# A change to a kernel

A Trainium2 kernel in Tile for eight cores. Each change is traced through the code before it is run; then its result is given, and at the end why.

## The inputs

From the reference program:

~~~python
kernel_name = 'mk_seq_preln_d2_jaxref_r8_7c849b'
~~~

The reference program's inputs, by name, type and shape, before any split over the cores:

~~~text
L0_attn_x: bfloat16 [2, 1024, 512]
L0_attn_Wq: bfloat16 [512, 512]
L0_attn_Wk: bfloat16 [512, 128]
L0_attn_Wv: bfloat16 [512, 128]
L0_attn_Wo: bfloat16 [512, 512]
L0_ffn_kernel: bfloat16 [512, 512]
L0_ffn_bias: bfloat16 [512]
L1_attn_qkv_w: bfloat16 [12288, 512]
L1_attn_out_w: bfloat16 [512, 4096]
L1_attn_gate_w: bfloat16 [4096, 512]
L1_attn_norm_w: bfloat16 [4096]
L1_ffn_W: bfloat16 [512, 512]
L1_ffn_b: bfloat16 [512]
L1_ffn_A: bfloat16 [64, 512]
L1_ffn_B: bfloat16 [512, 64]
L1_ffn_gate_w: bfloat16 [4, 512]
L1_ffn_gate_b: bfloat16 [4]
~~~

## The kernel

This version passes the check below.

~~~python
import numpy as np
import ml_dtypes
from concourse import mybir
import concourse.bass as bass
F32 = mybir.dt.float32
I32 = mybir.dt.int32
ET = mybir.EngineType
BF = mybir.dt.bfloat16
ACT = mybir.ActivationFunctionType
ALU = mybir.AluOpType
AX = mybir.AxisListType
G8 = [list(range(8))]
ALLC = ("core_a", "core_b", "hbm")
def input_shard_spec():
    return {
        "L0_attn_Wq": (None, ALLC),
        "L0_attn_Wk": (None, ALLC),
        "L0_attn_Wv": (None, ALLC),
        "L1_attn_qkv_w": (ALLC, None),
        "L1_attn_gate_w": (ALLC, None),
        "L1_attn_out_w": (None, ALLC),
        "L1_attn_norm_w": (ALLC,),
    }
def _bf(a):
    return np.ascontiguousarray(a.astype(np.float32)).astype(ml_dtypes.bfloat16)
def _tables():
    inv = 1.0 / 10000.0 ** (np.arange(0, 16, 2, dtype=np.float64) / 16)
    ang = np.arange(1024)[None, :] * inv[:, None]
    cos16 = np.repeat(np.cos(ang), 2, axis=0)
    sin16 = np.repeat(np.sin(ang), 2, axis=0)
    rope = np.stack(
        [np.concatenate([cos16, sin16], 0), np.concatenate([cos16, cos16], 0), np.concatenate([sin16, sin16], 0)], 1
    )
    rope = np.tile(rope, (4, 1, 1))
    base = 1.0 / 2.0 ** (8.0 / 32)
    factor = 1.0 - 1 / (32 - 1 + 1e-05) + 1e-05
    slope = base ** (np.arange(32) + 1.0) * factor
    i = np.arange(128)
    diff = i[None, :] - i[:, None]
    dm = np.where(diff[:, None, :] >= 0, np.exp(-slope[None, :, None] * np.maximum(diff, 0)[:, None, :]), 0.0)
    dm = dm.reshape(128, 8, 4, 128).transpose(1, 0, 2, 3)
    qd = np.exp(-slope[:, None] * (i + 1.0)).reshape(8, 1, 4, 128)
    qd = np.broadcast_to(qd, (8, 128, 4, 128))
    kd = np.exp(-slope[:, None] * (127.0 - i)).reshape(8, 4, 128).transpose(0, 2, 1)
    bd = np.broadcast_to(np.exp(-slope * 128).reshape(8, 1, 4), (8, 128, 4))
    sm = np.concatenate([kd, bd], 2)
    tri = (diff >= 0).astype(np.float64)
    return (
        _bf(rope),
        _bf(np.stack([dm, qd], 2)),
        np.ascontiguousarray(sm.astype(np.float32)),
        _bf(np.concatenate([np.eye(128), tri], 1)),
    )
def kernel(tc, ins, outs):
    nc = tc.nc
    out = outs[0]
    rope_np, dec_np, sm_np, id_np = _tables()
    rope_d = nc.inline_tensor(rope_np, name="rope_tab")
    dec_d = nc.inline_tensor(dec_np, name="decay_tab")
    sm_d = nc.inline_tensor(sm_np, name="decay_small")
    id_d = nc.inline_tensor(id_np, name="ident_tri")
    x_d = ins["L0_attn_x"]
    pid = nc.sync.partition_id()
    import contextlib
    with contextlib.ExitStack() as es:
        cst = es.enter_context(tc.sbuf_pool(name="cst", bufs=1))
        wk2 = es.enter_context(tc.sbuf_pool(name="wk2", bufs=2))
        rp = es.enter_context(tc.sbuf_pool(name="rp", bufs=11))
        wk3 = es.enter_context(tc.sbuf_pool(name="wk3", bufs=4))
        ps = es.enter_context(tc.psum_pool(name="ps", bufs=1))
        PSB = {"s": 2, "acc": 1, "qk": 2, "mm": 1}
        def mm(shape=(128, 512), dt=F32, tag="mm"):
            return ps.tile(list(shape), dt, name=tag, tag=tag, bufs=PSB[tag])
        def r4(shape, name):
            return rp.tile(list(shape), BF, name=name, tag="r4")
        def load(name, shape, src, eng=nc.sync, dt=BF):
            t = cst.tile(shape, dt, name=name)
            eng.dma_start(out=t[:], in_=src)
            return t
        man = contextlib.ExitStack()
        man.enter_context(tc.manual_schedule(engines={ET.PE, ET.Activation, ET.DVE, ET.Pool, ET.SP}))
        owT = cst.tile([128, 8, 4, 512], BF, name="owT")
        free8 = [owT[:, i] for i in range(8)]
        xt = {}
        def load_x(bt, h, parts=1):
            t = free8.pop(0)
            w = 4 // parts
            for i in range(parts):
                lo = 512 * h + 128 * w * i
                nc.sync.dma_start(
                    out=t[:, w * i : w * i + w, :], in_=x_d[bt, lo : lo + 128 * w, :].rearrange("(b p) d -> p b d", p=128)
                )
            xt[bt, h] = t
        wn = []
        def load_wn(j):
            t = free8.pop(0)
            nc.sync.dma_start(
                out=t[:, 0:3, :], in_=ins["L1_attn_qkv_w"][384 * j : 384 * j + 384, :].rearrange("(c p) d -> p c d", p=128)
            )
            nc.sync.dma_start(out=t[:, 3, :], in_=ins["L1_attn_gate_w"][128 * j : 128 * j + 128, :])
            wn.append(t)
        load_x(0, 0, 4)
        wk = load("wk", [128, 4, 16], ins["L0_attn_Wk"].rearrange("(k p) n -> p k n", p=128), nc.scalar)
        wq = load("wq", [128, 4, 64], ins["L0_attn_Wq"].rearrange("(k p) n -> p k n", p=128), nc.scalar)
        wv = load("wv", [128, 4, 16], ins["L0_attn_Wv"].rearrange("(k p) n -> p k n", p=128), nc.scalar)
        idt = load("idt", [128, 256], id_d[:, :])
        ident, tri = idt[:, 0:128], idt[:, 128:256]
        load_x(0, 1)
        rope = cst.tile([128, 2, 3, 512], BF, name="rope")
        nc.sync.dma_start(out=rope[:, 0], in_=rope_d[:, :, 0:512])
        load_wn(0)
        nc.sync.dma_start(out=rope[:, 1], in_=rope_d[:, :, 512:1024])
        load_wn(1)
        wo = load("wo", [128, 4, 512], ins["L0_attn_Wo"].rearrange("(k p) n -> p k n", p=128))
        xres = {bt: cst.tile([128, 512], BF, name=f"xres{bt}") for bt in range(2)}
        def load_xres(bt):
            v = x_d[bt].rearrange("(hb s a) d -> s hb a d", s=8, a=16)
            nc.sync.dma_start(out=xres[bt][:], in_=v[bass.ds(pid, 1)].rearrange("s hb a d -> (s hb) a d"))
        load_xres(0)
        load_x(1, 0)
        load_wn(2)
        wf = load("wf", [128, 4, 512], ins["L0_ffn_kernel"].rearrange("(k p) n -> p k n", p=128))
        bias0 = load("bias0", [1, 512], ins["L0_ffn_bias"].rearrange("(o n) -> o n", o=1))
        load_wn(3)
        ow_n = r4([128, 4, 512], "wtmp")
        nc.sync.dma_start(out=ow_n[:], in_=ins["L1_attn_out_w"].rearrange("(o p) c -> p o c", p=128))
        nw = load("nw", [128, 4], ins["L1_attn_norm_w"].rearrange("(j p) -> p j", p=128))
        load_x(1, 1)
        dec = cst.tile([128, 2, 4, 128], BF, name="dec")
        nc.sync.dma_start(out=dec[:], in_=dec_d[bass.ds(pid, 1), :, :, :, :].rearrange("c p t j n -> (c p) t j n"))
        dsm = cst.tile([128, 8], F32, name="dsm")
        nc.sync.dma_start(out=dsm[:], in_=sm_d[bass.ds(pid, 1), :, :].rearrange("c p j -> (c p) j"))
        dmask, qdec, kdec, bdec = dec[:, 0], dec[:, 1], dsm[:, 0:4], dsm[:, 4:8]
        load_xres(1)
        w1_n = r4([128, 4, 512], "wtmp")
        nc.sync.dma_start(out=w1_n[:], in_=ins["L1_ffn_W"].rearrange("(o p) d -> p o d", p=128))
        ag_n = cst.tile([68, 512], BF, name="ag_n")
        nc.sync.dma_start(out=ag_n[0:64, :], in_=ins["L1_ffn_A"][:, :])
        nc.sync.dma_start(out=ag_n[64:68, :], in_=ins["L1_ffn_gate_w"][:, :])
        lb_n = load("lb_n", [128, 4, 64], ins["L1_ffn_B"].rearrange("(o p) r -> p o r", p=128))
        bias1 = load("bias1", [1, 512], ins["L1_ffn_b"].rearrange("(o n) -> o n", o=1))
        gb = load("gb", [1, 4], ins["L1_ffn_gate_b"].rearrange("(o n) -> o n", o=1))
        mhalf = cst.tile([128, 4], F32, name="mhalf")
        nc.gpsimd.memset(mhalf[:], -0.5)
        ones = cst.tile([128, 128], BF, name="ones")
        nc.vector.memset(ones[:], 1.0)
        bones = cst.tile([128, 4], BF, name="bones")
        nc.vector.memset(bones[:], 0.0)
        for j in range(4):
            nc.vector.memset(bones[32 * j : 32 * j + 32, j : j + 1], 1.0)
        VA = {}
        for bt in range(2):
            for h in range(2):
                VA[bt, h] = cst.tile([128, 4, 32], BF, name=f"va{bt}{h}")
                nc.vector.memset(VA[bt, h][:], 1.0)
        warm = r4([128, 512], "warm")
        nc.vector.memset(warm[:], 0.0)
        wqp = cst.tile([128, 16, 32], BF, name="wqp")
        wq4 = wq[:].rearrange("p k (j d) -> p (k j) d", j=4)
        wkp = cst.tile([128, 2, 4, 8, 16], BF, name="wkp")
        nc.scalar.activation(wkp[:, 0], wk[:].unsqueeze(2).to_broadcast([128, 4, 8, 16]), ACT.Copy)
        nc.scalar.activation(
            wkp[:, 1, :, :, 0::2], wk[:, :, 1::2].unsqueeze(2).to_broadcast([128, 4, 8, 8]), ACT.Copy, scale=-1.0
        )
        nc.scalar.activation(wkp[:, 1, :, :, 1::2], wk[:, :, 0::2].unsqueeze(2).to_broadcast([128, 4, 8, 8]), ACT.Copy)
        nc.gpsimd.tensor_copy(out=wqp[:, :, 0:16], in_=wq4)
        nc.gpsimd.tensor_scalar(out=wqp[:, :, 16:32:2], in0=wq4[:, :, 1::2], scalar1=-1.0, scalar2=None, op0=ALU.mult)
        nc.gpsimd.tensor_copy(out=wqp[:, :, 17:32:2], in_=wq4[:, :, 0::2])
        def rstd_of(mv, eps, sl, n, r=None):
            if r is None:
                r = wk3.tile([128, 4], F32, name="rstd")
            nc.vector.tensor_scalar(out=r[sl, 0:n], in0=mv, scalar1=eps, scalar2=None, op0=ALU.add)
            nc.gpsimd.tensor_tensor(out=r[sl, 0:n], in0=r[sl, 0:n], in1=mhalf[sl, 0:n], op=ALU.pow)
            return r
        def evict(eng, out, in_, scale=None):
            if eng == "a":
                nc.scalar.activation(out, in_, ACT.Copy, scale=1.0 if scale is None else scale)
            elif scale is None:
                nc.vector.tensor_copy(out=out, in_=in_)
            else:
                nc.vector.tensor_scalar(out=out, in0=in_, scalar1=scale, scalar2=None, op0=ALU.mult)
        KT, QT, REC, HC, AO, KMX = {}, {}, {}, {}, {}, {}
        def a_prep(bt, h, ev="vvvv", xeng=None):
            x = xt[bt, h]
            st = wk2.tile([128, 4, 6], F32, name="a_st")
            mv = wk2.tile([128, 4, 2], F32, name="a_mv")
            r = wk3.tile([128, 4], F32, name="a_r")
            for b in range(4):
                nc.vector.bn_stats(out=st[:, b, :], in_=x[:, b, :])
                nc.vector.bn_aggr(out=mv[:, b, :], in_=st[:, b, :])
                if b % 2:
                    rstd_of(mv[:, b - 1 : b + 1, 1], 1e-5, slice(0, 128), 2, r[:, b - 1 : b + 1])
                yield
            xn = r4([128, 4, 512], "a_xn")
            for b in range(4):
                (xeng or nc.vector).tensor_scalar(
                    out=xn[:, b, :],
                    in0=x[:, b, :],
                    scalar1=mv[:, b, 0:1],
                    scalar2=r[:, b : b + 1],
                    op0=ALU.subtract,
                    op1=ALU.mult,
                )
                if b % 2:
                    yield
            xT = r4([128, 4, 512], "a_xT")
            for b in range(4):
                pt = mm((128, 4, 128), BF, tag="qk")
                for k in range(4):
                    nc.tensor.transpose(pt[:, k, :], xn[:, b, 128 * k : 128 * k + 128], ident)
                evict(ev[b], xT[:, :, 128 * b : 128 * b + 128], pt[:])
                yield
            pk, pk2 = mm(tag="qk"), mm(tag="qk")
            kt = cst.tile([128, 512], BF, name=f"kt{bt}{h}")
            t12 = wk2.tile([128, 1024], F32, name="a_t12", tag="a_t12", bufs=1)
            t1, t2 = t12[:, 0:512], t12[:, 512:1024]
            for i, dst in ((0, pk), (1, pk2)):
                for k in range(4):
                    nc.tensor.matmul(
                        dst[:],
                        lhsT=wkp[:, i, k].rearrange("p a b -> p (a b)"),
                        rhs=xT[:, k, :],
                        start=(k == 0),
                        stop=(k == 3),
                    )
                    if k < 3:
                        yield
                nc.vector.tensor_tensor(out=(t1, t2)[i], in0=dst[:], in1=rope[:, h, 1 + i], op=ALU.mult)
                yield
            (nc.vector if bt == 0 else nc.gpsimd).tensor_tensor(out=kt[:], in0=t1, in1=t2, op=ALU.add)
            pq = mm(tag="qk")
            for k in range(4):
                nc.tensor.matmul(
                    pq[:],
                    lhsT=wqp[:, 4 * k : 4 * k + 4].rearrange("p a b -> p (a b)"),
                    rhs=xT[:, k, :],
                    start=(k == 0),
                    stop=(k == 3),
                )
                if k < 3:
                    yield
            qt = cst.tile([128, 512], BF, name=f"qt{bt}{h}")
            nc.vector.tensor_tensor(out=qt[:], in0=pq[:], in1=rope[:, h, 0], op=ALU.mult)
            yield
            pvv = mm((128, 4, 16), tag="qk")
            for b in range(4):
                for k in range(4):
                    nc.tensor.matmul(
                        pvv[:, b, :], lhsT=xT[:, k, 128 * b : 128 * b + 128], rhs=wv[:, k, :], start=(k == 0), stop=(k == 3)
                    )
            nc.vector.tensor_copy(out=VA[bt, h][:, :, 0:16], in_=pvv[:])
            KT[bt, h], QT[bt, h] = kt, qt
            yield
        LIMIT = 60.0
        def a_flag(bt, h):
            sqq = wk2.tile([128, 512], BF, name="a_sqq", bufs=1)
            sqk = wk2.tile([32, 512], BF, name="a_sqk", bufs=1)
            nc.vector.tensor_tensor(out=sqk[:], in0=KT[bt, h][0:32, :], in1=KT[bt, h][0:32, :], op=ALU.mult)
            nc.vector.tensor_tensor(out=sqq[:], in0=QT[bt, h][:], in1=QT[bt, h][:], op=ALU.mult)
            yield
            pn = mm((128, 20), tag="mm")
            for b in range(4):
                nc.tensor.matmul(
                    pn[:, 4 * b : 4 * b + 4], lhsT=sqq[:, 128 * b : 128 * b + 128], rhs=bones[:], start=True, stop=True
                )
                nc.tensor.matmul(
                    pn[:, 16 + b : 17 + b], lhsT=sqk[:, 128 * b : 128 * b + 128], rhs=ones[0:32, 0:1], start=True, stop=True
                )
            mc = wk2.tile([128, 2], BF, name="a_mc")
            nc.vector.tensor_reduce(out=mc[:, 0:1], in_=pn[:, 0:16], axis=AX.X, op=ALU.max)
            nc.vector.tensor_reduce(out=mc[:, 1:2], in_=pn[:, 16:20], axis=AX.X, op=ALU.max)
            yield
            pf = mm((1, 2, 128), tag="mm")
            for i in range(2):
                nc.tensor.matmul(pf[:, i, :], lhsT=mc[:, i : i + 1], rhs=ident, start=True, stop=True)
            kq = cst.tile([1, 2], F32, name=f"kq{bt}{h}")
            nc.vector.tensor_reduce(out=kq[:], in_=pf[:], axis=AX.X, op=ALU.max)
            if h == 1:
                nc.vector.tensor_tensor(out=kq[:, 1:2], in0=kq[:, 1:2], in1=KMX[bt, 0][:, 1:2], op=ALU.max)
            KMX[bt, h] = kq
            fl = wk2.tile([1, 1], F32, name="a_fl")
            fi = cst.tile([1, 1], I32, name=f"fi{bt}{h}")
            nc.vector.tensor_tensor(out=fl[:], in0=kq[:, 0:1], in1=kq[:, 1:2], op=ALU.mult)
            nc.vector.tensor_scalar(out=fi[:], in0=fl[:], scalar1=2.0 * (4.0 * LIMIT) ** 2, scalar2=None, op0=ALU.is_gt)
            KMX[bt, h, "f"] = fi
            yield
        def a_exact(bt, h, ao):
            pt = mm((128, 4, 128), BF, tag="qk")
            po = mm((128, 17), tag="mm")
            sp = mm((128, 2, 512), tag="s")[:, 0]
            spare = gbuf[1][:].rearrange("p h r f -> p (h r f)")
            sn = spare[:, 0:2048].bitcast(F32)
            pb = spare[:, 2048:3072].rearrange("p (b k) -> p b k", b=8)
            pbt = spare[:, 3072:4096].rearrange("p (b k) -> p b k", b=8)
            mx = wk2.tile([128, 2], F32, name="x_mx", bufs=1)
            rc = wk2.tile([128, 1], F32, name="x_rc", bufs=1)
            nc.tensor.transpose(pt[:, 0, :], tri, ident)
            neg = wk2.tile([128, 128], F32, name="x_neg", bufs=1)
            nc.vector.tensor_scalar(out=neg[:], in0=pt[:, 0, :], scalar1=1e30, scalar2=-1e30, op0=ALU.mult, op1=ALU.add)
            for q in range(4):
                nb = 4 * h + q + 1
                for j in range(4):
                    js = slice(32 * j, 32 * j + 32)
                    for hk in range(h + 1):
                        n = min(nb - 4 * hk, 4)
                        nc.tensor.matmul(
                            sp[:, 0 : 128 * n],
                            lhsT=QT[bt, h][js, 128 * q : 128 * q + 128],
                            rhs=KT[bt, hk][js, 0 : 128 * n],
                            start=True,
                            stop=True,
                            tile_position=(32 * j, 0),
                        )
                        full = n - 1 if hk == h else n
                        if full:
                            nc.vector.tensor_copy(out=sn[:, 512 * hk : 512 * hk + 128 * full], in_=sp[:, 0 : 128 * full])
                        if hk == h:
                            nc.vector.tensor_tensor(
                                out=sn[:, 512 * hk + 128 * full : 512 * hk + 128 * n],
                                in0=sp[:, 128 * full : 128 * n],
                                in1=neg[:],
                                op=ALU.add,
                            )
                    nc.vector.tensor_reduce(out=mx[:, 0:1], in_=sn[:, 0 : 128 * nb], axis=AX.X, op=ALU.max)
                    nc.vector.tensor_scalar(out=mx[:, 1:2], in0=mx[:, 0:1], scalar1=-0.25, scalar2=None, op0=ALU.mult)
                    nc.scalar.activation(
                        pb[:, 0:nb, :].rearrange("p b k -> p (b k)"), sn[:, 0 : 128 * nb], ACT.Exp, bias=mx[:, 1:2], scale=0.25
                    )
                    for b0 in range(0, nb, 4):
                        n = min(nb - b0, 4)
                        for b in range(n):
                            nc.tensor.transpose(pt[:, b, :], pb[:, b0 + b, :], ident)
                        nc.vector.tensor_copy(out=pbt[:, b0 : b0 + n, :], in_=pt[:, 0:n, :])
                    for b in range(nb):
                        nc.tensor.matmul(
                            po[:],
                            lhsT=pbt[:, b, :],
                            rhs=VA[bt, b // 4][:, b % 4, 0:17],
                            start=(b == 0),
                            stop=(b == nb - 1),
                        )
                    nc.vector.reciprocal(out=rc[:], in_=po[:, 16:17])
                    nc.vector.tensor_scalar(out=ao[:, q, j, :], in0=po[:, 0:16], scalar1=rc[:], scalar2=None, op0=ALU.mult)
        gbuf = {bt: cst.tile([128, 2, 8, 256], BF, name=f"gbuf{bt}") for bt in range(2)}
        def a_attn(bt, h):
            qt = QT[bt, h]
            po = mm((128, 4, 4, 17), tag="acc")
            nch = 4 * h + 4
            flag = a_flag(bt, h)
            def pv(c, pt):
                hk, ck = divmod(c, 4)
                for q in range(max(0, c - 4 * h), 4):
                    for j in range(4):
                        nc.tensor.matmul(
                            po[:, q, j, :],
                            lhsT=pt[:, j, 128 * q : 128 * q + 128],
                            rhs=VA[bt, hk][:, ck, 0:17],
                            start=(c == 0 and q == 0 and j == 0),
                            stop=(c == nch - 1 and q == 3 and j == 3),
                            skip_group_check=True,
                        )
            prev = None
            for c in range(nch):
                hk, ck = divmod(c, 4)
                off = max(0, 128 * c - 512 * h)
                pt = r4([128, 4, 512], "a_pt")
                for jj in range(2):
                    sp = mm((128, 2, 512), tag="s")
                    for i in range(2):
                        j = 2 * jj + i
                        nc.tensor.matmul(
                            sp[:, i, off:512],
                            lhsT=KT[bt, hk][32 * j : 32 * j + 32, 128 * ck : 128 * ck + 128],
                            rhs=qt[32 * j : 32 * j + 32, off:512],
                            start=True,
                            stop=True,
                            tile_position=(32 * j, 0),
                        )
                    nc.scalar.activation(pt[:, 2 * jj : 2 * jj + 2, off:512], sp[:, :, off:512], ACT.Exp, scale=0.25)
                    if hk == h:
                        nc.gpsimd.tensor_tensor(
                            out=pt[:, 2 * jj : 2 * jj + 2, off : off + 128],
                            in0=pt[:, 2 * jj : 2 * jj + 2, off : off + 128],
                            in1=tri.unsqueeze(1).to_broadcast([128, 2, 128]),
                            op=ALU.mult,
                        )
                    if jj == 1:
                        if prev is not None:
                            pv(c - 1, prev)
                        if c in (0, 2, 3):
                            next(flag)
                    yield
                prev = pt
            pv(nch - 1, prev)
            yield
            rc = wk2.tile([128, 4, 4], F32, name="a_rc")
            nc.vector.reciprocal(out=rc[:], in_=po[:, :, :, 16])
            ao = wk2.tile([128, 4, 4, 16], BF, name="a_ao")
            nc.vector.tensor_tensor(
                out=ao[:], in0=po[:, :, :, 0:16], in1=rc[:].unsqueeze(3).to_broadcast([128, 4, 4, 16]), op=ALU.mult
            )
            yield
            unsafe = nc.values_load(
                KMX[bt, h, "f"][0:1, 0:1], engines=[ET.PE, ET.Activation, ET.DVE], min_val=0, max_val=1
            )
            with tc.If(unsafe > 0):
                a_exact(bt, h, ao)
            rec = wk2.tile([64, 8, 64], BF, name="a_rec")
            with tc.collective(replica_groups=G8, shared_outs=[rec[:]], sems=1) as cc:
                inc = cc.remote_dma_broadcast_einops(
                    rec[:],
                    ao[:].rearrange("p b j d -> p b (j d)"),
                    remote_sem=cc.sems[0],
                    rearrange="R (S a) b c -> S (b a) R c",
                )
                cc.wait_inc(cc.sems[0], inc, acquire=[rec[:]])
            REC[bt, h] = rec
            yield
        x2t = {bt: cst.tile([128, 512], F32, name=f"x2_{bt}") for bt in range(2)}
        lb = cst.tile([64, 512], BF, name="lb")
        def norm_bf(src, sl, name, res, eps=1e-5):
            st = wk2.tile([128, 6], F32, name=name + "_st")
            mv = wk2.tile([128, 2], F32, name=name + "_mv")
            nc.vector.bn_stats(out=st[sl, :], in_=src)
            nc.vector.bn_aggr(out=mv[sl, :], in_=st[sl, :])
            r = rstd_of(mv[sl, 1:2], eps, sl, 1)
            yield
            y = wk2.tile([128, 512], BF, name=name + "_y", bufs=1)
            nc.vector.tensor_scalar(
                out=y[sl, :], in0=src, scalar1=mv[sl, 0:1], scalar2=r[sl, 0:1], op0=ALU.subtract, op1=ALU.mult
            )
            res.append(y)
        def stage_b(bt, h):
            rec = REC[bt, h]
            sl = slice(64 * h, 64 * h + 64)
            pt = mm((128, 4, 64), BF)
            for k in range(4):
                nc.tensor.transpose(
                    pt[:, k, :], rec[:].rearrange("p r c -> p (r c)")[:, 128 * k : 128 * k + 128], ident[0:64, 0:64]
                )
            aoT = wk2.tile([128, 4, 64], BF, name="b_aoT")
            nc.vector.tensor_copy(out=aoT[:], in_=pt[:])
            yield
            p1 = mm()
            for k in range(4):
                nc.tensor.matmul(p1[sl, :], lhsT=aoT[:, k, :], rhs=wo[:, k, :], start=(k == 0), stop=(k == 3))
            x1 = wk2.tile([128, 512], F32, name="b_x1", bufs=1)
            nc.vector.tensor_tensor(out=x1[sl, :], in0=p1[sl, :], in1=xres[bt][sl, :], op=ALU.add)
            def tr(y, name):
                pt = mm((128, 4, 64), BF)
                for k in range(4):
                    nc.tensor.transpose(pt[:, k, :], y[sl, 128 * k : 128 * k + 128], ident[sl, sl])
                yT = wk2.tile([128, 4, 64], BF, name=name, bufs=1)
                nc.vector.tensor_copy(out=yT[:], in_=pt[:])
                return yT
            res = []
            yield from norm_bf(x1[sl, :], sl, "b1", res)
            yield
            y1T = tr(res[0], "b_y1T")
            yield
            p2 = mm()
            nc.tensor.matmul(p2[sl, :], lhsT=ones[0:1, 0:64], rhs=bias0[0:1, :], start=True, stop=False)
            for k in range(4):
                nc.tensor.matmul(p2[sl, :], lhsT=y1T[:, k, :], rhs=wf[:, k, :], start=False, stop=(k == 3))
            x2 = x2t[bt]
            nc.vector.tensor_tensor(out=x2[sl, :], in0=p2[sl, :], in1=x1[sl, :], op=ALU.add)
            yield from norm_bf(x2[sl, :], sl, "b2", res)
            yield
            hS = tr(res[1], "b_hS")
            hT = r4([128, 8, 4, 4, 16], "b_hR")
            hv = hT[:].rearrange("p r k b a -> p r (k b a)")
            with tc.collective(replica_groups=G8, shared_outs=[hv], sems=1) as cc:
                inc = cc.remote_dma_broadcast_einops(
                    hv, hS[:].rearrange("p k t -> p (k t)"), remote_sem=cc.sems[0], repeat="R p f -> S p R f"
                )
                cc.wait_inc(cc.sems[0], inc, acquire=[hv])
            yield
            yield
            hC = r4([128, 4, 4, 8, 16], "hC")
            HC[bt, h] = hC
            for b in range(4):
                nc.vector.tensor_copy(out=hC[:, b], in_=hT[:, :, :, b].rearrange("p r k a -> p k r a"))
                if b % 2:
                    yield
        wT = cst.tile([128, 4, 3, 4, 128], BF, name="wT")
        gT = cst.tile([128, 4, 4, 128], BF, name="gT")
        def prep_qkv(j, ev="vvvv", tag="qk"):
            for c in range(4):
                pt = mm((128, 4, 128), BF, tag=tag)
                for k in range(4):
                    nc.tensor.transpose(pt[:, k, :], wn[j][:, c, 128 * k : 128 * k + 128], ident)
                evict(ev[c], wT[:, :, c, j, :] if c < 3 else gT[:, :, j, :], pt[:], 0.5)
                yield
        w1T = cst.tile([128, 4, 512], BF, name="w1T")
        agT = cst.tile([128, 4, 68], BF, name="agT")
        def prep_out():
            owT_l = r4([128, 4, 512], "wtmp")
            nws = cst.tile([128, 4], F32, name="nws")
            nc.vector.tensor_scalar(out=nws[:], in0=nw[:], scalar1=0.5, scalar2=None, op0=ALU.mult)
            for j in range(4):
                pt = mm((128, 4, 128), BF)
                for o in range(4):
                    nc.tensor.transpose(pt[:, o, :], ow_n[:, o, 128 * j : 128 * j + 128], ident)
                nc.vector.tensor_scalar(
                    out=owT_l[:, j, :],
                    in0=pt[:].rearrange("p o c -> p (o c)"),
                    scalar1=nws[:, j : j + 1],
                    scalar2=None,
                    op0=ALU.mult,
                )
                yield
            for j in range(4):
                ov = owT[:, :, j, :]
                with tc.collective(replica_groups=G8, shared_outs=[ov], sems=1) as cc:
                    inc = cc.remote_dma_broadcast_einops(
                        ov, owT_l[:, j, :], remote_sem=cc.sems[0], repeat="R p f -> S p R f"
                    )
                    cc.wait_inc(cc.sems[0], inc, acquire=[ov])
                yield
        def prep_ffn():
            for o in range(4):
                pt = mm((128, 4, 128), BF)
                for k in range(4):
                    nc.tensor.transpose(pt[:, k, :], w1_n[:, o, 128 * k : 128 * k + 128], ident)
                nc.vector.tensor_copy(out=w1T[:, :, 128 * o : 128 * o + 128], in_=pt[:])
                yield
            pt = mm((128, 4, 68), BF)
            for k in range(4):
                nc.tensor.transpose(pt[:, k, :], ag_n[:, 128 * k : 128 * k + 128], ident[0:68, 0:68])
            nc.vector.tensor_copy(out=agT[:], in_=pt[:])
            yield
            pt = mm((64, 4, 128), BF)
            for o in range(4):
                nc.tensor.transpose(pt[:, o, :], lb_n[:, o, :], ident)
            nc.vector.tensor_copy(out=lb[:], in_=pt[:].rearrange("p o c -> p (o c)"))
            yield
        ssr = {bt: cst.tile([128, 8], F32, name=f"ssr{bt}") for bt in range(2)}
        kvst, GS, SSS = {}, {}, {}
        def chunk(n, tanh_silu):
            bt, h, c = n // 8, (n // 4) % 2, n % 4
            hC = HC[bt, h][:, c].rearrange("p k r a -> p k (r a)")
            T = {}
            def act(name, sp):
                t = wk2.tile([128, 512], BF, name="c_" + name)
                if name == "tg":
                    nc.scalar.activation(t[:], sp[:], ACT.Tanh)
                    nc.gpsimd.tensor_scalar(out=t[:], in0=t[:], scalar1=1.0, scalar2=None, op0=ALU.add)
                elif tanh_silu:
                    u = wk2.tile([128, 512], BF, name="c_u")
                    nc.scalar.activation(u[:], sp[:], ACT.Tanh)
                    nc.vector.scalar_tensor_tensor(out=t[:], in0=u[:], scalar=1.0, in1=sp[:], op0=ALU.add, op1=ALU.mult)
                else:
                    nc.scalar.activation(t[:], sp[:], ACT.Silu, scale=2.0)
                T[name] = t
            def unit(name):
                sp = mm(tag="qk")
                if name == "vn":
                    for k in range(4):
                        nc.tensor.matmul(
                            sp[:], lhsT=hC[:, k], rhs=wT[:, k, 2].rearrange("p j d -> p (j d)"), start=(k == 0), stop=(k == 3)
                        )
                else:
                    w = {"qT": wT[:, :, 0], "kT": wT[:, :, 1], "tg": gT[:]}[name]
                    for j in range(4):
                        for k in range(4):
                            nc.tensor.matmul(
                                sp[:, 128 * j : 128 * j + 128], lhsT=w[:, k, j, :], rhs=hC[:, k], start=(k == 0), stop=(k == 3)
                            )
                act(name, sp)
            first = h == 0 and c == 0
            last = h == 1 and c == 3
            def chain():
                kT, qT, vn, tg = (T[x][:].rearrange("p (j n) -> p j n", j=4) for x in ("kT", "qT", "vn", "tg"))
                if not first:
                    kv_old = kvst[bt]
                    qd = wk2.tile([128, 4, 128], BF, name="c_qd")
                    nc.gpsimd.tensor_tensor(out=qd[:], in0=qT, in1=qdec, op=ALU.mult)
                    if not last:
                        kvd = wk2.tile([128, 4, 128], BF, name="c_kvd", bufs=1)
                        nc.gpsimd.tensor_tensor(
                            out=kvd[:], in0=kv_old[:], in1=bdec.unsqueeze(2).to_broadcast([128, 4, 128]), op=ALU.mult
                        )
                pp = mm((128, 2, 4, 128), tag="s")
                p1 = pp[:, 0]
                for j in range(4):
                    nc.tensor.matmul(p1[:, j, :], lhsT=kT[:, j], rhs=qT[:, j], start=True, stop=True)
                sm = wk2.tile([128, 4, 128], BF, name="c_sm")
                nc.vector.tensor_tensor(out=sm[:], in0=p1, in1=dmask, op=ALU.mult)
                if not last:
                    pt = pp[:, 1].rearrange("p j n -> p (j n)").bitcast(BF)[:, 0:512].rearrange("p (j n) -> p j n", j=4)
                    for j in range(4):
                        nc.tensor.transpose(pt[:, j, :], kT[:, j], ident)
                    kd = wk2.tile([128, 4, 128], BF, name="c_kd")
                    nc.vector.tensor_tensor(
                        out=kd[:], in0=pt, in1=kdec.unsqueeze(2).to_broadcast([128, 4, 128]), op=ALU.mult
                    )
                yield
                yield
                pp = mm((128, 2, 4, 128), tag="s")
                po, pkv = pp[:, 0], pp[:, 1]
                for j in range(4):
                    nc.tensor.matmul(po[:, j, :], lhsT=vn[:, j], rhs=sm[:, j, :], start=True, stop=first)
                    if not first:
                        nc.tensor.matmul(po[:, j, :], lhsT=kv_old[:, j, :], rhs=qd[:, j, :], start=False, stop=True)
                sq = wk2.tile([128, 4, 128], BF, name="c_sq")
                nc.scalar.activation(sq[:], po, ACT.Square)
                if c == 0:
                    GS[bt, h] = r4([128, 8, 4, 4, 16], "c_gs")
                    SSS[bt, h] = wk2.tile([128, 4, 1], F32, name="c_sss")
                gs, sss = GS[bt, h], SSS[bt, h]
                if not last:
                    for j in range(4):
                        nc.tensor.matmul(pkv[:, j, :], lhsT=kd[:, j, :], rhs=vn[:, j], start=True, stop=True)
                    kv = wk2.tile([128, 4, 128], BF, name="c_kv")
                    if first:
                        nc.vector.tensor_copy(out=kv[:], in_=pkv)
                    else:
                        nc.vector.tensor_tensor(out=kv[:], in0=pkv, in1=kvd[:], op=ALU.add)
                    kvst[bt] = kv
                nc.vector.tensor_tensor(
                    out=gs[:, :, :, c, :].rearrange("p s j a -> p j s a"),
                    in0=tg.rearrange("p j (s a) -> p j s a", a=16),
                    in1=po.rearrange("p j (s a) -> p j s a", a=16),
                    op=ALU.mult,
                )
                yield
                pss = mm((128, 1), tag="qk")
                for j in range(4):
                    nc.tensor.matmul(pss[:], lhsT=sq[:, j, :], rhs=ones[:, 0:1], start=(j == 0), stop=(j == 3))
                nc.vector.tensor_copy(out=sss[:, c, :], in_=pss[:])
                if c == 3:
                    gb_ = gbuf[bt][:, h]
                    sr = ssr[bt][64 * h : 64 * h + 64, :].unsqueeze(2)
                    with tc.collective(replica_groups=G8, shared_outs=[gb_, sr], sems=1) as cc:
                        i1 = cc.remote_dma_broadcast_einops(
                            sr, sss[:], remote_sem=cc.sems[0], rearrange="R (S a) b c -> S (b a) R c"
                        )
                        i2 = cc.remote_dma_broadcast_einops(
                            gb_,
                            gs[:].rearrange("p s j b a -> p s (j b a)"),
                            remote_sem=cc.sems[0],
                            rearrange="R p S f -> S p R f",
                        )
                        cc.wait_inc(cc.sems[0], i1 + i2, acquire=[gb_, sr])
                yield
            return unit, chain
        def stage_d(bt, half=None):
            sl = slice(0, 128) if half is None else slice(64 * half, 64 * half + 64)
            rows = sl.stop - sl.start
            ss = wk2.tile([128, 1], F32, name="d_ss")
            nc.vector.tensor_reduce(out=ss[sl], in_=ssr[bt][sl, :], axis=AX.X, op=ALU.add)
            nc.vector.tensor_scalar(out=ss[sl], in0=ss[sl], scalar1=1.0 / 4096, scalar2=1e-5, op0=ALU.mult, op1=ALU.add)
            nc.gpsimd.tensor_tensor(out=ss[sl], in0=ss[sl], in1=mhalf[sl, 0:1], op=ALU.pow)
            po = mm(tag="acc")
            nn = 32 if half is None else 16
            for n in range(nn):
                for t in range(2):
                    R, j = n // 4, n % 4
                    if half is not None:
                        R += 4 * t
                    nc.tensor.matmul(
                        po[64 * t : 64 * t + 64, :],
                        lhsT=gbuf[bt][:, t if half is None else half, R, 64 * j : 64 * j + 64],
                        rhs=owT[:, R, j, :],
                        start=(n == 0),
                        stop=(n == nn - 1),
                    )
                if n % 4 == 3:
                    yield
            x3 = wk2.tile([128, 512], F32, name="d_x3", bufs=1)
            if half is None:
                nc.vector.scalar_tensor_tensor(
                    out=x3[:], in0=po[:], scalar=ss[:], in1=x2t[bt][:], op0=ALU.mult, op1=ALU.add
                )
            else:
                sc_ = wk2.tile([128, 1], F32, name="d_ss2")
                other = slice(64 - 64 * half, 128 - 64 * half)
                nc.vector.tensor_copy(out=sc_[other], in_=ss[sl])
                nc.vector.scalar_tensor_tensor(
                    out=x3[sl], in0=po[sl, :], scalar=ss[sl], in1=x2t[bt][sl, :], op0=ALU.mult, op1=ALU.add
                )
                nc.vector.scalar_tensor_tensor(
                    out=x3[sl], in0=po[other, :], scalar=sc_[other], in1=x3[sl], op0=ALU.mult, op1=ALU.add
                )
            res = []
            yield from norm_bf(x3[sl, :], sl, "d", res)
            y = res[0]
            yield
            pt = mm((128, 4, 128), BF)
            for k in range(4):
                nc.tensor.transpose(pt[:, k, 0:rows], y[sl, 128 * k : 128 * k + 128], ident[sl, sl])
            yT = wk2.tile([128, 4, 128], BF, name="d_yT", bufs=1)
            nc.vector.tensor_copy(out=yT[:, :, 0:rows], in_=pt[:, :, 0:rows])
            yield
            pa = mm((128, 68), tag="qk")
            for k in range(4):
                nc.tensor.matmul(pa[sl], lhsT=yT[:, k, 0:rows], rhs=agT[:, k, :], start=(k == 0), stop=False)
            nc.tensor.matmul(pa[sl, 64:68], lhsT=ones[0:1, 0:rows], rhs=gb[0:1, :], start=False, stop=True)
            pw = mm(tag="acc")
            nc.tensor.matmul(pw[sl], lhsT=ones[0:1, 0:rows], rhs=bias1[0:1, :], start=True, stop=False)
            for k in range(4):
                nc.tensor.matmul(pw[sl], lhsT=yT[:, k, 0:rows], rhs=w1T[:, k, :], start=False, stop=False)
            yield
            sc = wk2.tile([128, 4], F32, name="d_sc")
            nc.vector.tensor_copy(out=sc[sl], in_=pa[sl, 64:68])
            mx = wk2.tile([128, 2], F32, name="d_mx")
            m01, m23 = mx[sl, 0:1], mx[sl, 1:2]
            c_ = wk2.tile([128, 4], F32, name="d_c")
            nc.vector.tensor_tensor(out=mx[sl], in0=sc[sl, 0:4:2], in1=sc[sl, 1:4:2], op=ALU.max)
            m123 = wk2.tile([128, 1], F32, name="d_m123")
            m012 = wk2.tile([128, 1], F32, name="d_m012")
            nc.vector.tensor_tensor(out=m123[sl], in0=m23, in1=sc[sl, 1:2], op=ALU.max)
            nc.vector.tensor_tensor(out=m012[sl], in0=m01, in1=sc[sl, 2:3], op=ALU.max)
            nc.vector.tensor_tensor(out=c_[sl, 0:1], in0=m123[sl], in1=sc[sl, 0:1], op=ALU.is_gt)
            nc.vector.tensor_tensor(out=c_[sl, 1:2], in0=m23, in1=m01, op=ALU.is_gt)
            nc.vector.tensor_tensor(out=c_[sl, 2:3], in0=sc[sl, 3:4], in1=m012[sl], op=ALU.is_gt)
            xa = wk2.tile([128, 64], BF, name="d_xa")
            nc.vector.tensor_copy(out=xa[sl, 0:8], in_=pa[sl, 0:8])
            for i, (lo, hi) in enumerate(((8, 16), (16, 32), (32, 64))):
                nc.vector.tensor_scalar(
                    out=xa[sl, lo:hi], in0=pa[sl, lo:hi], scalar1=c_[sl, i : i + 1], scalar2=None, op0=ALU.mult
                )
            yield
            px = mm((64, 128), BF)
            nc.tensor.transpose(px[:, 0:rows], xa[sl], ident[sl, sl])
            xaT = wk2.tile([64, 128], BF, name="d_xaT")
            nc.vector.tensor_copy(out=xaT[:, 0:rows], in_=px[:, 0:rows])
            yield
            nc.tensor.matmul(pw[sl], lhsT=xaT[:, 0:rows], rhs=lb[:], start=False, stop=True)
            fin = wk2.tile([128, 512], BF, name="d_fin", bufs=1)
            nc.vector.tensor_tensor(out=fin[sl], in0=pw[sl], in1=x3[sl], op=ALU.add)
            allf = gbuf[0][:].rearrange("p h r f -> p (h r f)").rearrange("p (r f) -> p r f", r=8)[sl]
            with tc.collective(replica_groups=G8, shared_outs=[allf], sems=1) as cc:
                inc = cc.remote_dma_broadcast_einops(allf, fin[sl], remote_sem=cc.sems[0], repeat="R p f -> S p R f")
                cc.wait_inc(cc.sems[0], inc, acquire=[allf])
            for i in range(rows // 16):
                hb = sl.start // 16 + i
                (nc.sync if i % 2 == 0 or half is None else nc.scalar).dma_start(
                    out=out[bt, 128 * hb : 128 * hb + 128, :].rearrange("(r a) f -> a r f", a=16),
                    in_=allf[16 * i : 16 * i + 16, :, :],
                )
            yield
        def step(g, n=1):
            for _ in range(n):
                if next(g, "end") == "end":
                    return False
            return True
        def drain(g):
            while step(g):
                pass
        def seq(*fs):
            for f in fs:
                yield from f()
        def pause(n):
            for _ in range(n):
                yield
        pwm = mm(tag="mm")
        def warmup(n):
            for i in range(n):
                nc.tensor.matmul(pwm[:], lhsT=warm[:, 0:128], rhs=warm[:], start=True, stop=True)
        warmup(8)
        p00, p01 = a_prep(0, 0, "aavv"), a_prep(0, 1)
        q0 = prep_qkv(0, "aaaa", "mm")
        step(p00, 6)
        for b in range(4):
            step(p00)
            if b < 3:
                warmup(1)
        step(p01, 2)
        step(q0, 2)
        step(p00, 4)
        step(p01, 2)
        step(q0, 1)
        step(p00, 4)
        step(q0, 1)
        drain(p00)
        at = a_attn(0, 0)
        for i in range(8):
            step(at)
            step(p01, 2)
        fill = seq(
            lambda: prep_qkv(1),
            lambda: prep_qkv(2),
            lambda: prep_qkv(3),
            lambda: a_prep(1, 0),
            lambda: a_prep(1, 1),
            prep_ffn,
        )
        step(at)
        drain(p01)
        step(at)
        at01 = a_attn(0, 1)
        step(at01, 2)
        drain(at)
        b00 = stage_b(0, 0)
        def pairs(n, f=2):
            for _ in range(n):
                step(at01)
                step(fill, f)
        pairs(2)
        step(b00)
        pairs(1, 1)
        step(b00)
        pairs(2)
        step(b00, 2)
        pairs(1, 1)
        step(b00)
        pairs(2)
        step(b00, 2)
        pairs(6)
        step(at01)
        step(fill, 2)
        step(at01)
        while (1, 0) not in QT:
            step(fill)
        man.close()
        prev = None
        NT = 5
        with tc.block(schedule_with_timeline_sim=True):
            drain(at01)
            drain(b00)
            def attn1():
                for h in range(2):
                    while (1, h) not in QT:
                        step(fill)
                    yield from a_attn(1, h)
            at1 = attn1()
            lat = seq(
                lambda: stage_b(0, 1),
                lambda: stage_b(1, 0),
                prep_out,
                lambda: stage_b(1, 1),
                lambda: stage_d(0),
                lambda: stage_d(1, 0),
            )
            def lat_ready():
                if (0, 1) not in HC:
                    return True
                if (1, 0) not in REC:
                    return False
                if (1, 0) in HC and (1, 1) not in REC:
                    return False
                return True
            for n in range(17):
                if n < 16:
                    bt, h = n // 8, (n // 4) % 2
                    while (bt, h) not in HC:
                        if not lat_ready():
                            step(at1)
                        step(lat)
                    unit, chain = chunk(n, n < NT)
                for i, name in enumerate(("vn", "kT", "qT", "tg")):
                    if n < 16:
                        unit(name)
                    if prev is not None:
                        step(prev)
                    if n < 4:
                        step(fill, 2)
                        step(at1, 2)
                    if n == 3 and i == 3:
                        drain(at1)
                        drain(fill)
                    if lat_ready() and n < 16:
                        step(lat)
                if prev is not None:
                    drain(prev)
                prev = chain() if n < 16 else None
            drain(lat)
            drain(stage_d(1, 1))
~~~

## The check

Each version is built for the chip and then run in the instruction-level simulator with its race detector on. The run must end, and the outputs must be finite and agree with the reference within bounds. A version can fail by a data race, a semaphore race, a deadlock, NaN or inf, wrong values, a read of memory that it has not written, or a refusal by the build. The simulator fills memory that was never written with NaN and refuses most reads of bytes that still belong to an earlier tile. Tile gives a tile its slot at its first write; tiles of one tag take their slots in the order in which the code first writes them, while other ready work may be reordered; a deadlock over slots is found when the kernel is built.

## Change 1, to the kernel above

~~~diff
--- before.py
+++ after.py
@@ -754,8 +754,8 @@
         def pause(n):
             for _ in range(n):
                 yield
-        pwm = mm(tag="mm")
         def warmup(n):
+            pwm = mm(tag="mm")
             for i in range(n):
                 nc.tensor.matmul(pwm[:], lhsT=warm[:, 0:128], rhs=warm[:], start=True, stop=True)
         warmup(8)
@@ -778,6 +778,7 @@
         for i in range(8):
             step(at)
             step(p01, 2)
+            warmup(2 if i < 3 else 1)
         fill = seq(
             lambda: prep_qkv(1),
             lambda: prep_qkv(2),
@@ -791,7 +792,9 @@
         step(at)
         at01 = a_attn(0, 1)
         step(at01, 2)
+        warmup(2)
         drain(at)
+        warmup(1)
         b00 = stage_b(0, 0)
         def pairs(n, f=2):
             for _ in range(n):
~~~

### Trace

1. The diff, hunk by hunk.
 - Hunk 1 moves `pwm = mm(tag="mm")` into `warmup`. Each call now makes its own [128, 512] F32 tile under tag "mm" (`bufs` 1, one 2 KiB bank).
 - Hunk 2 adds `warmup(2 if i < 3 else 1)` at the end of each of the eight trips over `at` and `p01`. It reads `warm` (tag "r4", pool `rp`, 11 slots).
 - Hunk 3 adds `warmup(2)` before `drain(at)` and `warmup(1)` after it. `drain(at)` holds the `tc.If` with `a_exact`, whose `po` is tag "mm".

2. PSUM total. Tag "s" takes 2 slots of 4 KiB (four banks), "acc" one, "qk" two and "mm" one: eight banks. The pwm shape is unchanged, so no bank is added.

3. Is another "mm" tile still in use across a warmup call, which with one slot would stop PE for ever? The early calls, `warmup(8)` and three `warmup(1)`, come before the first `step(q0, 2)`. The steps of `q0` then number 2+1+1 = 4. Each allocates, transposes into and evicts its own tile before its `yield`, so none is open when the loop starts.

4. The loop by hand. With h = 0, nch = 4, and trip i is c = i//2, jj = i%2. `next(flag)` runs at i = 1, 5 and 7.
 - i = 0: score matmuls, exp, two steps of p01 on "qk", then two matmuls to a fresh pwm. The slot's previous holder is q0's last tile, evicted by Activation earlier in program order.
 - i = 1: the flag makes only `sqk` and `sqq`, no "mm".
 - i = 5: the flag writes `pn`, both `tensor_reduce` calls read it, and then it yields. pwm follows and waits on those reduces.
 - i = 7: `pf` is written and reduced into `kq`; pwm follows.
 Every "mm" tile has its last access, in program order, before the next one's first write.

5. Could that wait close a cycle under `manual_schedule`? At i = 5 PE carries the `pn` matmuls, p01's work, then the warmup matmul waiting for DVE's reduces. The reduces stand on DVE behind work fed by earlier PE instructions. Every wait points backward, so there is no cycle.

6. Neighbours on the bank: can the warmup matmul write while DVE still reads `pn` or `pf`? The Trainium skill's PSUM page says a TensorE write against a VectorE read of one bank and quadrant raises a collision. Here the shared slot forces the new tile to wait for the old tile's release, which depends on all its accessors. Two pwm tiles in succession have only PE writers, and the same page says matmuls complete in program order.

7. Operands. `warm` is [128, 512] BF, zeroed by `nc.vector.memset(warm[:], 0.0)`. The slice `warm[:, 0:128]` is stationary, 512 columns move, and `start=True, stop=True` needs no prior contents. Nobody reads pwm, so its values reach no output.

8. `warm` now lives longer: does "r4" run out? Through trip 7 the tiles made are ow_n, w1_n, warm, xn and xT for (0,0), xn and xT for (0,1), and four `a_pt`: exactly 11 even with no release. `at01`'s first `a_pt` is the twelfth. By then xn and xT of (0,0) are finished (`drain(p00)`) and so are the pair of (0,1) (`drain(p01)`). Would a strict rotation send the twelfth to ow_n's slot? ow_n lives until `prep_out`, so the old code would block there too; slots come from the free pool. The last `warmup(1)` precedes `b00`, `pairs` and all fill work, so the tighter later phases have `warm` released.

9. Around the If. `step(at01, 2)` covers c = 0: `acc` and "s" writes and the first flag part, no "mm". `warmup(2)` writes pwm and finishes on PE. Inside the If, `po` takes the "mm" slot, and its last reader is a DVE `tensor_scalar` in the same block. The following `warmup(1)` waits on that release. Could a skipped branch leave the wait unmet? Scheduling treats the If as a unit, and the old successor, `pn` of `at01` at c = 2, took the slot from the same `po`. The new pwm occupies the same place in the chain. Afterwards that `pn` inherits a PE-only tile.

10. Weighing. No semaphore, shape or output-bearing value changes. The riskiest access is the pwm write right after `pn` or `po`, closed by the fresh `mm(tag="mm")` inside `warmup`, which makes it wait for the reader. The longer life of `warm` fits the 11 slots. The forecast is that the check is met.

Verdict before the run: it passes the check (chance of passing: 90 in 100).

### Result

The version passed the check.

## Why change 1 passed

A near version deadlocked:

~~~text
concourse.bass_interp.DeadlockException: Deadlock detected!
Tile mm_274 (needed by I-275, InstMatmult from kernel.py::491) is waiting for a slot of tag 'mm' (without tag= or offset=, a tile's tag is its name) of pool 'ps' (bufs=1); all of that tag's slots are held by mm_208.
If the tiles on a line above must be live at the same time, raise bufs= for their tag or give some of them another tag.
Core 0, ins I-276, InstMatmult from kernel.py::491 deadlocked waiting for instruction I-275, InstMatmult from kernel.py::491 to start in instruction I-276
[cut]
~~~

From that version to this one:

~~~diff
--- before.py
+++ after.py
@@ -755,6 +755,6 @@
             for _ in range(n):
                 yield
-        pwm = mm(tag="mm")
         def warmup(n):
+            pwm = mm(tag="mm")
             for i in range(n):
                 nc.tensor.matmul(pwm[:], lhsT=warm[:, 0:128], rhs=warm[:], start=True, stop=True)
~~~

The likeliest break was the single "mm" slot (`PSB` gives 1). The language rule that decides it: a tile holds its slot from its first write until a release that depends on all its accessors. Here `pwm = mm(tag="mm")` stands inside `warmup`, so each call's tile ends with that call's matmuls. `q0`'s tiles, `pn`, `pf` and `po` each have their last accessor traced before the next "mm" tile's first write, so every slot wait points backward.

The near version differs only in that line's place: one `pwm`, made before `warmup`, served all calls. Its message says mm_274 waits for "mm" while mm_208 holds it. Line 491 of the kernel is the transpose in `prep_qkv`, which only `q0` runs under tag "mm", so mm_274 is the first tile of `q0` and mm_208 is that shared `pwm`. `pwm` could not be released before `warmup(1)` after `drain(at)`, while `q0`'s transposes stand earlier in PE's manually scheduled order: a cycle.

The original kernel also had the outer tile, but its last `warmup(1)` came before `step(q0, 2)`, which protected it.

The trace in hindsight. Steps 3 to 5 decided it: no other "mm" tile is open when a fresh `pwm` takes the slot.

Step 4 is false for i = 0: "two steps of p01 on "qk"". `p01` had taken four steps, its statistics, so its two steps in trip 0 run the two `xn` halves and touch no PSUM.

Step 9 is false three times. "`acc` and "s" writes": at c = 0 `prev` is None, so `pv` is not called and `acc` is not written. "the old successor, `pn` of `at01` at c = 2": the first `step(b00)` comes sooner, after `pairs(2)`, and its `pt` takes "mm" by default; that `pt` also follows the new `pwm`. "Afterwards that `pn` inherits a PE-only tile" falls with it: the second `step(b00)` also comes before that `pn`, so `pn` takes the slot from `p1` of `stage_b`, which DVE reads.

The result settles the doubts over the If and the "r4" slots for the build and simulator. The chip was not run.

To carry over. When calls are added to a helper that writes a tile from a one-slot tag, check whether the tile is made per call or once: one made once keeps the slot through its last call and blocks every tile of that tag written between.
